# A change to a kernel

A Trainium2 kernel in raw Bass. Each change is traced through the code before it is run; then its result is given, and at the end why.

## The inputs

The reference program's inputs, by name, type and shape:

~~~text
L0_attn_x: float32 [4, 1024, 256]
L0_attn_q_w: float32 [256, 256]
L0_attn_k_w: float32 [256, 256]
L0_attn_v_w: float32 [256, 256]
L0_attn_q_b: float32 [256]
L0_attn_k_b: float32 [256]
L0_attn_v_b: float32 [256]
L0_attn_out_w: float32 [256, 256]
L0_attn_out_b: float32 [256]
L0_ffn_ln1_w: float32 [256]
L0_ffn_ln2_w: float32 [256]
L0_ffn_Wq: float32 [256, 256]
L0_ffn_Wk: float32 [256, 256]
L0_ffn_Wv: float32 [256, 256]
L0_ffn_Wo: float32 [256, 256]
L0_ffn_A: float32 [256, 16]
L0_ffn_B: float32 [16, 1024]
L0_ffn_W_in_base: float32 [1024, 256]
L0_ffn_W_up_base: float32 [1024, 256]
L0_ffn_W_down: float32 [256, 1024]
~~~

## The kernel

This version passes the check below. Parts that the changes do not touch are left out, as marked.

~~~python
from contextlib import ExitStack
import numpy as np
import concourse.bass as bass
from concourse import mybir
F32 = mybir.dt.float32
BF16 = mybir.dt.bfloat16
F32R = mybir.dt.float32r
ALU = mybir.AluOpType
ACT = mybir.ActivationFunctionType
AX = mybir.AxisListType
P = 128
B, S, D = 4, 1024, 256
H, HD = 16, 16
F = 1024
R = 16
KC = D // P
FC = F // P
CH = 512
CT = CH // P
HALVES = S // CH
GH = 4
# ... lines 22 to 24 left out
ST = S // P
VW = 32
# ... lines 27 to 29 left out
SROWS = HD * len(Q_PARTS)
AROWS = SROWS + 2
SETS = 3
SCALE = HD ** -0.5
REPS = P // R
# ... lines 35 to 40 stand in the diff
MASKED = -1e30
class Program:
    def __init__(self, nc, ctx, a, out):
        self.nc, self.ctx, self.a, self.out = nc, ctx, a, out
    def sb(self, name, shape, dt=F32, ctx=None):
        return (ctx or self.ctx).enter_context(self.nc.sbuf_tensor(name, shape, dt))
    def ps(self, name, shape, ctx, dt=F32):
        return ctx.enter_context(self.nc.psum_tensor(name, shape, dt))
    def sem(self, name):
        return self.ctx.enter_context(self.nc.semaphore(name))
def build(nc, a, out):
    with ExitStack() as ctx:
        p = Program(nc, ctx, a, out)
        p.q_scr = [nc.dram_tensor(f"q_scr{n}", (PARTS, B * D, S), BF16, kind="Internal").ap() for n in range(2)]
        p.k_scr = [nc.dram_tensor(f"k_scr{n}", (PARTS, B * D, S), BF16, kind="Internal").ap() for n in range(2)]
        p.v_scr = [nc.dram_tensor(f"v_scr{n}", (GROUPS, S, GH * VW), F32, kind="Internal").ap() for n in range(2)]
        p.att_scr = [nc.dram_tensor(f"att_scr{n}", (GROUPS, S, GD), F32, kind="Internal").ap() for n in range(2)]
        p.u_scr = nc.dram_tensor("u_scr", (B * S, D), F32, kind="Internal").ap()
        p.zT_scr = nc.dram_tensor("zT_scr", (D, B * S), F32, kind="Internal").ap()
        p.ident = p.sb("ident", [P, P])
        p.ident_bf = p.sb("ident_bf", [P, P], BF16)
        p.causal = p.sb("causal", [P, 2, P], BF16)
        p.eps = p.sb("eps", [P, 2])
        p.x_all = p.sb("x_all", [P, B * ST, D])
        p.qa = [p.sb(f"q{s}", [P, GH, S], BF16) for s in range(SETS)]
        p.ka = [p.sb(f"k{s}", [P, GH, S], BF16) for s in range(SETS)]
        p.va = [p.sb(f"v{s}", [P, ST, GH, VW]) for s in range(SETS)]
        p.loaded = [[p.sem(f"loaded{n}_{s}") for s in range(SETS)] for n in range(2)]
        p.waits_apart = p.sem("waits_apart")
# ... lines 70 to 77 stand in the diff
                weights = FfnWeights(p, lasting, passing)
                attention(p, 1, causal=True, behind=weights)
            feed_forward(p, weights)
def constants(p):
    nc = p.nc
    x_rows = [(h * CH, (h + 1) * CH) for h in range(HALVES)] + [(b * S, (b + 1) * S) for b in range(1, B)]
    p.x_in = [p.sem(f"x_in{n}") for n in range(len(x_rows))]
    def load_x(sp, n):
        lo, hi = x_rows[n]
        sp.dma_start(p.x_all[:, lo // P:hi // P, :], p.a["x"][lo:hi, :].rearrange("(t p) c -> p t c", p=P)).then_inc(p.x_in[n], 16)
    p.load_x = load_x
    zeroed, shaped = p.sem("const_zeroed"), p.sem("constants_shaped")
    with nc.Block() as block:
        @block.sync
        def _(sp):
# ... lines 93 to 95 left out
        def _(pool):
            nc.gpsimd.memset(p.ident[:], 0.0).then_inc(zeroed, 1)
            nc.gpsimd.memset(p.ident_bf[:], 0.0).then_inc(zeroed, 1)
            nc.gpsimd.memset(p.causal[:], 0.0).then_inc(zeroed, 1)
# ... lines 100 to 105 left out
            for form, step in ((0, -1), (1, 1)):
                nc.gpsimd.affine_select(out=p.causal[:, form, :], in_=p.causal[:, form, :], compare_op=ALU.is_ge, fill=MASKED, base=0,
                                        pattern=[[step, P]], channel_multiplier=-step).then_inc(shaped, 1)
            pool.wait_ge(shaped, 4)
def wait_apart(p, eng, sem, value):
    eng.wait_ge(sem, value)
    eng.sem_inc(p.waits_apart, 1)
def rows_in(w):
    return w.rearrange("(k p) n -> p k n", p=P)
def load_group(p, sp, layer, g, s):
    rows = bass.ds(g * GD, GD)
    for j in range(len(Q_PARTS)):
        for t, scr, part in ((p.qa[s], p.q_scr[layer], Q_PARTS[j]), (p.ka[s], p.k_scr[layer], K_PARTS[j])):
            sp.dma_start(t[j * HD:(j + 1) * HD, :, :], scr[part, rows, :].rearrange("(h d) t -> d h t", d=HD)).then_inc(p.loaded[layer][s], 16)
    sp.dma_start(p.va[s][:].rearrange("p t h c -> p t (h c)"),
                 p.v_scr[layer][bass.ds(g, 1), :, :].rearrange("o (t p) c -> p (o t) c", p=P)).then_inc(p.loaded[layer][s], 16)
# ... lines 122 to 125 left out
def project_rope(p):
    nc, a = p.nc, p.a
    with ExitStack() as ctx:
        def sb(name, shape, dt=F32):
            return p.sb("r_" + name, shape, dt, ctx)
        def sem(name):
            return p.sem("r_" + name)
        NAMES = ("v", "q", "qr", "k", "kr")
        w = sb("w", [P, len(NAMES), KC, D])
        w_half = [sb(f"w_{n}", [P, len(NAMES), KC, D], F32R) for n in ("hi", "lo")]
        bias = sb("bias", [P, 4, KC])
        vbias = sb("vbias", [P, D])
        cos, sin = sb("cos", [P, S]), sb("sin", [P, S])
        stats = [sb(f"stats{h}", [P, CT, 6]) for h in range(2)]
        mv = [sb(f"mv{h}", [P, CT, 2]) for h in range(2)]
        sd = [sb(f"sd{h}", [P, CT]) for h in range(2)]
        rstd = [sb(f"rstd{h}", [P, CT]) for h in range(2)]
        xn = [sb(f"xn{h}", [P, CT, D]) for h in range(2)]
        xnT = [[sb(f"xnT_{n}{h}", [P, KC, CH], F32R) for n in ("hi", "lo")] for h in range(2)]
# ... lines 145 to 150 left out
        t_ps = p.ps("r_t_ps", [P, KC, CH], ctx)
        pair_ps = [p.ps(f"r_pair_ps{u}", [P, 2, CH], ctx) for u in range(2)]
        v_ps = p.ps("r_v_ps", [P, CT, D], ctx)
# ... lines 154 to 157 left out
        part_done = [sem(f"part{n}_done") for n in range(PARTS)]
        v_done, v_copied, v_ones = sem("v_done"), sem("v_copied"), sem("v_ones")
        ones_set = sem("ones_set")
        parts_free = [sem(f"parts_free{u}") for u in range(2 * KC)]
        vout_free = [sem(f"vout_free{h}") for h in range(2)]
# ... lines 163 to 169 stand in the diff
            return b * UB + (h * UC + u)
        def steps(eng, step):
            with eng.Fori(0, B - 1) as b:
                step((b, 0), (b, 1), (b + 1, 0))
                step((b, 1), (b + 1, 0), (b + 1, 1))
            step((B - 1, 0), (B - 1, 1), None)
            step((B - 1, 1), None, None)
        with nc.Block() as block:
            @block.sync
            def _(sp):
                for u in range(UC):
                    sp.sem_inc(parts_free[u], 16)
                for h in range(HALVES):
                    sp.sem_inc(vout_free[h], 16 * NG)
# ... lines 184 to 186 left out
                def store(b, h):
                    wait_apart(p, sp, v_copied, chunk(b, h) + 2)
                    store_v(sp, p.v_scr[0], b, h, vout[h], vout_free[h])
                    for u in range(UC):
                        m = u % KC
                        scr = (p.q_scr if u < KC else p.k_scr)[0]
                        wait_apart(p, sp, part_done[2], unit(b, h, u) + 1 + AHEAD)
                        sp.dma_start(scr[:, bass.ds(b * D + m * P, P), h * CH:(h + 1) * CH].rearrange("a r t -> r a t"),
# ... lines 195 to 210 left out
            def _(pool):
                def add(b, h, u):
                    k, n = u % 2, unit(b, h, u)
                    pool.wait_ge(cos_done, n + 1)
                    pool.wait_ge(sin_done, n + 1 + AHEAD)
                    pool.wait_ge(rest_done, n + 1)
                    nc.gpsimd.tensor_tensor(t_sum[k][:], t_cos[k][:], t_sin[k][:], ALU.add).then_inc(sum_done, 1)
                def last_part(b, h, u):
                    k = u % 2
                    pool.wait_ge(part_done[1], unit(b, h, u) + 1)
                    nc.gpsimd.tensor_tensor(parts[u][:, 2, :], rest[k][:], parts[u][:, 1, :], ALU.subtract).then_inc(part_done[2], 1)
                def step(this, turned, normed):
                    for u in range(UC):
                        add(*this, u)
# ... lines 225 to 227 left out
                for j in range(len(NAMES)):
                    pool.wait_ge(hi_made, j + 1)
                    nc.gpsimd.tensor_tensor(w_half[1][:, j, :, :], w[:, j, :, :], w_half[0][:, j, :, :].bitcast(F32), ALU.subtract).then_inc(lo_made, 1)
                for h in range(2):
                    nc.gpsimd.memset(vout[h][:], 1.0).then_inc(v_ones, 1)
                pool.wait_ge(v_ones, 2)
# ... lines 234 to 236 left out
                pool.sem_inc(sum_done, AHEAD)
                pool.sem_inc(part_done[2], AHEAD)
                steps(pool, step)
            @block.scalar
            def _(act):
                for j, n in enumerate(NAMES):
                    act.dma_start(w[:, j, :, :], rows_in(a["w_" + n])).then_inc(w_in, 16)
                for t, n in ((bias, "qk_bias"), (vbias, "v_bias"), (cos, "cos"), (sin, "sin")):
                    act.dma_start(t[:], a[n]).then_inc(tables_in, 16)
                def root(b, h):
                    act.wait_ge(mv_done, CT * (chunk(b, h) + 1))
                    nc.scalar.activation(sd[h][:], mv[h][:, :, 1], ACT.Sqrt, bias=p.eps[:, 0:1]).then_inc(sd_done, 1)
                def round_turned(b, h):
                    act.wait_ge(t_done, chunk(b, h) + 1 + AHEAD)
                    nc.scalar.copy(xnT[h][0][:], t_ps[:]).then_inc(hi_done, 1)
                def first_part(b, h, u):
                    k = u % 2
                    act.wait_ge(parts_free[u], 16 * (chunk(b, h) + 1))
                    act.wait_ge(sum_done, unit(b, h, u) + 1 + AHEAD)
                    nc.scalar.copy(parts[u][:, 0, :], t_sum[k][:]).then_inc(part_done[0], 1)
                def second_part(b, h, u):
                    k = u % 2
                    act.wait_ge(rest_done, unit(b, h, u) + 1 + AHEAD)
                    nc.scalar.copy(parts[u][:, 1, :], rest[k][:]).then_inc(part_done[1], 1)
# ... lines 261 to 273 left out
                for j in range(len(NAMES)):
                    nc.scalar.copy(w_half[0][:, j, :, :], w[:, j, :, :]).then_inc(hi_made, 1)
# ... lines 276 to 278 left out
            def _(dve):
                def moments(b, h):
                    n = chunk(b, h)
                    for t in range(CT):
                        nc.vector.bn_stats(stats[h][:, t, :], tile_of(p.x_all, n * CT + t)).then_inc(stats_done, 1)
                    wait_apart(p, dve, stats_done, CT * (n + 1))
                    for t in range(CT):
                        nc.vector.bn_aggr(mv[h][:, t, :], stats[h][:, t, :]).then_inc(mv_done, 1)
                def normalize(b, h):
                    n = chunk(b, h)
                    dve.wait_ge(sd_done, n + 1)
                    nc.vector.reciprocal(rstd[h][:], sd[h][:]).then_inc(rstd_done, 1)
                    dve.wait_ge(rstd_done, n + 1)
                    dve.wait_ge(t_done, n + 1)
                    for t in range(CT):
                        nc.vector.tensor_scalar(xn[h][:, t, :], tile_of(p.x_all, n * CT + t),
                                                mv[h][:, t, 0:1], rstd[h][:, t:t + 1], ALU.subtract, ALU.mult).then_inc(xn_done, 1)
                def rest_turned(b, h):
                    dve.wait_ge(hi_done, chunk(b, h) + 1)
                    nc.vector.tensor_tensor(xnT[h][1][:], t_ps[:], xnT[h][0][:].bitcast(F32), ALU.subtract).then_inc(lo_done, 1)
                def turn_by_angle(b, h, u):
# ... lines 300 to 303 left out
                    nc.vector.scalar_tensor_tensor(t_cos[k][:], pair_ps[k][:, 0, :], bias[:, j, m:m + 1], cos[:, cols],
                                                   ALU.add, ALU.mult).then_inc(cos_done, 1)
                    nc.vector.scalar_tensor_tensor(t_sin[k][:], pair_ps[k][:, 1, :], bias[:, j + 1, m:m + 1], sin[:, cols],
                                                   ALU.add, ALU.mult).then_inc(sin_done, 1)
                def take_rest(b, h, u):
# ... lines 309 to 311 left out
                    nc.vector.tensor_tensor(rest[k][:], t_sum[k][:], parts[u][:, 0, :], ALU.subtract).then_inc(rest_done, 1)
                def step(this, turned, normed):
                    b, h = this
                    dve.wait_ge(v_done, chunk(b, h) + 1)
                    dve.wait_ge(vout_free[h], 16 * NG * (b + 1))
                    nc.vector.tensor_tensor(vout[h][:, :, :, 0:HD], v_ps[:].rearrange("p t (h c) -> p t h c", c=HD),
                                            vbias[:].rearrange("p (h c) -> p h c", c=HD).unsqueeze(1).broadcast_to([P, CT, H, HD]),
                                            ALU.add).then_inc(v_copied, 1)
# ... lines 320 to 350 left out
            def _(pe):
                def turn(b, h):
# ... lines 353 to 355 left out
                    for kc in range(KC):
                        for t in range(CT):
                            last = nc.tensor.transpose(t_ps[:, kc, t * P:(t + 1) * P], xn[h][:, t, kc * P:(kc + 1) * P], p.ident[:])
                    last.then_inc(t_done, 1)
                def step(this, turned, normed):
# ... lines 361 to 364 left out
                    for t in range(CT):
                        for kc in range(KC):
                            for i, (wh, xh) in enumerate(HALF_PAIRS):
                                last = nc.tensor.matmul(v_ps[:, t, :], xnT[h][xh][:, kc, t * P:(t + 1) * P], w_half[wh][:, 0, kc, :],
                                                        start=kc == 0 and i == 0, stop=kc == KC - 1 and i == 2)
                    last.then_inc(v_done, 1)
                    for u in range(UC):
# ... lines 372 to 375 left out
                        for j in range(2):
                            name = 1 + 2 * (u // KC) + j
                            for kc in range(KC):
                                for i, (wh, xh) in enumerate(HALF_PAIRS):
                                    last = nc.tensor.matmul(pair_ps[u % 2][:, j, :], w_half[wh][:, name, kc, m * P:(m + 1) * P], xnT[h][xh][:, kc, :],
# ... lines 381 to 386 left out
def attention(p, layer, causal, behind):
    nc = p.nc
    qa, ka, va, loaded, att_scr = p.qa, p.ka, p.va, p.loaded[layer], p.att_scr[layer]
    with ExitStack() as ctx:
        def sb(name, shape, dt=F32):
            return p.sb(f"a{layer}_" + name, shape, dt, ctx)
        def sem(name):
            return p.sem(f"a{layer}_" + name)
# ... lines 395 to 408 left out
        STEPS = ST * GH
# ... lines 410 to 448 left out
        with nc.Block() as block:
            @block.sync
            def _(sp):
# ... lines 452 to 481 left out
            def _(pool):
                behind.prepare(pool)
            @block.scalar
            def _(act):
# ... lines 486 to 517 left out
            def _(dve):
# ... lines 519 to 523 left out
                def negate(g_of, number, ps):
                    dve.wait_ge(ring_full, number + 1)
                    dve.wait_ge(neg_in, 32 * (g_of + 1))
                    nc.vector.tensor_scalar(neg_max[:, 0, :], ps[0:GH * ST, 0:P], -1.0, None, ALU.mult).then_inc(neg_hi_done, 1)
                    dve.wait_ge(neg_hi_done, g_of + 1)
                    nc.vector.scalar_tensor_tensor(neg_max[:, 1, :], ps[0:GH * ST, 0:P], -1.0, neg_max[:, 0, :],
                                                   ALU.mult, ALU.subtract).then_inc(ring_free, 1)
                def divide(g, number, ps):
# ... lines 532 to 536 left out
                    nc.vector.tensor_tensor(o_out[:], o_t[:, :, 0:HD], rden[:].unsqueeze(2).to_broadcast([P, ST * GH, HD]),
                                            ALU.mult).then_inc(ring_free, 1)
# ... lines 539 to 548 left out
                dve.sem_inc(ring_free, AHEAD)
# ... lines 550 to 561 left out
            def _(pe):
                def score(s, u, number, ps):
# ... lines 564 to 566 left out
                    for lo in range(0, width, CH):
                        hi = min(width, lo + CH)
                        diagonal = causal and hi == width
                        last = nc.tensor.matmul(ps[:, lo:hi], qa[s][0:SROWS, h, qt * P:(qt + 1) * P], ka[s][0:SROWS, h, lo:hi],
                                                start=True, stop=not diagonal)
                    if causal:
                        last = nc.tensor.matmul(ps[:, width - P:width], p.ident_bf[:], p.causal[:, 0, :], start=False, stop=True)
                    last.then_inc(ring_full, 1)
                def turn_max(s, number, ps, read):
                    pe.wait_ge(ring_free, read + AHEAD)
                    pe.wait_ge(ring_free, number + 1)
                    nc.tensor.transpose(ps[0:GH * ST, 0:P], row_max[s][:].rearrange("p h t -> p (h t)"), p.ident[:]).then_inc(ring_full, 1)
                def turn_out(g, number, ps):
                    pe.wait_ge(o_copied, HALVES * (g + 2))
                    pe.wait_ge(ring_free, number + 1)
                    for t in range(ST):
                        last = nc.tensor.transpose(ps[:, t * P:(t + 1) * P], o_sb[:, t * P:(t + 1) * P], p.ident[:])
                    last.then_inc(ring_full, 1)
                def weigh(g, s, kt, c):
                    for bank, lo, hi in banks_of(kt):
                        if bank != c:
                            continue
                        pe.wait_ge(exp_done, EXPS * g + EXPS_UNTIL[kt] + AHEAD)
                        if kt == 0:
                            pe.wait_ge(o_copied, HALVES * g + c + 1)
                        for h in range(GH):
                            last = nc.tensor.matmul(o_ps[h * VW:(h + 1) * VW, lo:hi], va[s][:, kt, h, :], probs[kt % 2][:, h, lo:hi],
                                                    start=kt == 0, stop=kt == (hi // P - 1 if causal else ST - 1))
                        last.then_inc(pv_done, 1)
                def keys_by_queries(g, s, n):
# ... lines 597 to 599 left out
                    for c, lo, hi in banks_of(kt):
# ... lines 601 to 603 left out
                        last = nc.tensor.matmul(s_ps[m % 2][:, lo - c * CH:hi - c * CH], ka[s][0:AROWS, h, kt * P:(kt + 1) * P],
                                                qa[s][0:AROWS, h, lo:hi], start=True, stop=not diagonal)
                        if diagonal:
                            last = nc.tensor.matmul(s_ps[m % 2][:, lo - c * CH:lo - c * CH + P], p.ident_bf[:], p.causal[:, 1, :],
                                                    start=False, stop=True)
                        last.then_inc(s_full, 1)
                def steps(g, s, n0, n1, before, between, after=lambda n: None):
                    for n in range(n0, n1, 2):
# ... lines 612 to 617 left out
                        if causal:
# ... lines 619 to 624 left out
                def body(g, k, i, units):
                    where = {unit: n for n, unit in enumerate(units)}
                    sets = {"score": (k + 1) % SETS, "next": (k + 2) % SETS}
                    def make(inner, kinds):
                        def make_units(n):
                            for unit in units_of(n, inner):
# ... lines 631 to 638 left out
                                else:
                                    if kind == "next" and u == 0:
                                        pe.wait_ge(loaded[sets[kind]], 16 * LOADS * (i + (k + 2) // SETS + 1))
# ... lines 642 to 644 left out
                    steps(g, k, TURN, STEPS, None, make(True, scores), make(True, transposes))
# ... lines 646 to 649 left out
                pe.wait_ge(loaded[0], 16 * LOADS)
# ... lines 651 to 653 left out
                pe.wait_ge(loaded[1], 16 * LOADS)
# ... lines 655 to 663 left out
                steps(g, k, TURN, STEPS, None, lambda n: None)
                for c in range(HALVES):
                    weigh(g, k, ST - 1, c)
                turn_out(g, END, slot(END))
def load_attention(sp, scr, b, h, att, loaded):
    for hg in range(NG):
        sp.dma_start(att[:, :, hg * GD:(hg + 1) * GD],
                     scr[bass.ds(b * NG + hg, 1), h * CH:(h + 1) * CH, :].rearrange("o (t p) c -> p (o t) c", p=P)).then_inc(loaded, 16)
# ... lines 672 to 700 stand in the diff
def project_ffn(p, inputs):
    nc = p.nc
    with ExitStack() as ctx:
        def sb(name, shape, dt=F32):
# ... lines 705 to 717 stand in the diff
        sd = [[sb(f"sd{j}{h}", [P, CT]) for h in range(2)] for j in range(3)]
        rstd = [[sb(f"rstd{j}{h}", [P, CT]) for h in range(2)] for j in range(3)]
        rest = [sb(f"rest{k}", [P, CH]) for k in range(2)]
        parts = [sb(f"parts{k}", [P, PARTS, CH], BF16) for k in range(2 * KC)]
        vout = [sb(f"v{h}", [P, CT, H, VW]) for h in range(2)]
        attT_ps = p.ps("f_attT_ps", [P, KC, CH], ctx)
# ... lines 724 to 730 stand in the diff
        sd_done, rstd_done = [sem(f"sd_done{j}") for j in range(3)], [sem(f"rstd_done{j}") for j in range(3)]
        scaled_done, square_done = sem("scaled_done"), sem("square_done")
        u_done, z_done = sem("u_done"), sem("z_done")
        unit_done, rest_done = sem("unit_done"), sem("rest_done")
        part_done = [sem(f"part{n}_done") for n in range(PARTS)]
        v_done, v_copied = sem("v_done"), sem("v_copied")
# ... lines 737 to 739 left out
        zT_free = [sem(f"zT_free{h}") for h in range(2)]
        UC = 2 * KC
        UB = UC * HALVES
        def chunk(b, h):
            return b * HALVES + h
# ... lines 745 to 752 left out
        with nc.Block() as block:
            @block.sync
            def _(sp):
                def load(b, h):
                    wait_apart(p, sp, att_turned, chunk(b, h) + 1)
                    load_attention(sp, p.att_scr[0], b, h, att[h], att_in[h])
                def step(b, h, ahead):
                    n = chunk(b, h)
                    if ahead:
# ... lines 762 to 768 stand in the diff
                    for i in range(UC):
                        m = i % KC
                        scr = (p.q_scr if i < KC else p.k_scr)[1]
                        wait_apart(p, sp, part_done[2], unit(b, h, i) + 1 + AHEAD)
                        sp.dma_start(scr[:, bass.ds(b * D + m * P, P), h * CH:(h + 1) * CH].rearrange("a r t -> r a t"),
                                     parts[i][:]).then_inc(parts_free[i], 16)
                for i in range(UC):
                    sp.sem_inc(parts_free[i], 16)
                for h in range(2):
                    sp.sem_inc(u_free[h], 16)
                    sp.sem_inc(zT_free[h], 16)
                    sp.sem_inc(vout_free[h], 16 * NG)
# ... lines 781 to 795 left out
                for h in range(2):
                    wait_apart(p, sp, vout_free[h], 16 * NG * (B + 1))
                    wait_apart(p, sp, u_free[h], 16 * (B + 1))
                    wait_apart(p, sp, zT_free[h], 16 * (B + 1))
            @block.gpsimd
            def _(pool):
# ... lines 802 to 809 stand in the diff
                        nc.gpsimd.tensor_tensor(parts[i][:, 2, :], rest[i % 2][:], parts[i][:, 1, :], ALU.subtract).then_inc(part_done[2], 1)
# ... lines 811 to 820 stand in the diff
            def _(act):
                def root(b, h, j):
                    if j < 2:
                        act.wait_ge(mv_done[j], CT * (chunk(b, h) + 1))
                        nc.scalar.activation(sd[j][h][:], mv[j][h][:, :, 1], ACT.Sqrt, bias=p.eps[:, 0:1]).then_inc(sd_done[j], 1)
# ... lines 826 to 828 left out
                def scale_z(b, h):
# ... lines 830 to 832 left out
                    act.wait_ge(z_turned, n + 1)
                    for t in range(CT):
                        nc.scalar.activation(z[h][:, t, :], u[h][:, t, :], ACT.Copy, scale=rstd[2][h][:, t:t + 1]).then_inc(z_done, 1)
                def front_copy(b, h):
                    act.wait_ge(att_turned, chunk(b, h) + 1 + AHEAD)
                    nc.scalar.copy(attT[h][:], attT_ps[:]).then_inc(attT_done, 1)
                def split(b, h, i):
                    k, n = i % 2, unit(b, h, i)
                    act.wait_ge(parts_free[i], 16 * (chunk(b, h) + 1))
                    act.wait_ge(unit_done, n + 1)
                    nc.scalar.copy(parts[i][:, 0, :], unit_ps[k][:]).then_inc(part_done[0], 1)
# ... lines 844 to 854 stand in the diff
                        root(*norms, 1)
                    split(b, h, 0)
                    split(b, h, 1)
                    if norms:
                        root(*norms, 2)
                    split(b, h, 2)
                    if norms:
# ... lines 862 to 868 stand in the diff
                    root(0, 0, j)
                scale_z(0, 0)
                steps(act, step)
            @block.vector
            def _(dve):
                def moments(b, h, j, src, ready):
# ... lines 875 to 881 stand in the diff
                        nc.vector.bn_aggr(mv[j][h][:, t, :], stats[j][h][:, t, :]).then_inc(mv_done[j], 1)
                def invert(b, h, j):
                    n = chunk(b, h)
                    dve.wait_ge(sd_done[j], n + 1)
                    nc.vector.reciprocal(rstd[j][h][:], sd[j][h][:]).then_inc(rstd_done[j], 1)
# ... lines 887 to 893 stand in the diff
                def norm_y(b, h):
                    n = chunk(b, h)
# ... lines 896 to 902 stand in the diff
                    invert(b, h, 1)
                    dve.wait_ge(rstd_done[1], n + 1)
                    nc.vector.tensor_tensor(scaled[h][:], mv[1][h][:, :, 1], rstd[1][h][:], ALU.mult).then_inc(scaled_done, 1)
                    dve.wait_ge(scaled_done, n + 1)
                    nc.vector.tensor_tensor(square[h][:], scaled[h][:], rstd[1][h][:], ALU.mult).then_inc(square_done, 1)
                    dve.wait_ge(u_free[h], 16 * (b + 1))
                    for t in range(CT):
                        nc.vector.tensor_scalar(u[h][:, t, :], tile_of(p.x_all, n * CT + t), mv[1][h][:, t, 0:1],
                                                rstd[1][h][:, t:t + 1], ALU.subtract, ALU.mult).then_inc(u_done, 1)
                def take_rest(b, h, i):
                    k, n = i % 2, unit(b, h, i)
                    dve.wait_ge(part_done[0], n + 1)
                    dve.wait_ge(part_done[2], n + 1)
                    nc.vector.tensor_tensor(rest[k][:], unit_ps[k][:], parts[i][:, 0, :], ALU.subtract).then_inc(rest_done, 1)
# ... lines 917 to 924 stand in the diff
                    take_rest(b, h, 0)
                    if norms:
                        norm_x1(*norms)
                    take_rest(b, h, 1)
                    take_rest(b, h, 2)
                    if norms:
                        invert(*norms, 2)
                    take_rest(b, h, 3)
# ... lines 933 to 939 stand in the diff
                    take_y(0, h)
                norm_y(0, 0)
                moments(0, 0, 1, lambda tile, t: tile_of(p.x_all, tile), x1_done)
                norm_x1(0, 0)
                invert(0, 0, 2)
                dve.wait_ge(v_ones, 2)
                steps(dve, step)
            @block.tensor
            def _(pe):
                def turn(ps, src, done):
                    for kc in range(KC):
                        for t in range(CT):
                            last = nc.tensor.transpose(ps[:, kc, t * P:(t + 1) * P], src[:, t, kc * P:(kc + 1) * P], p.ident[:])
                    last.then_inc(done, 1)
                def turn_att(b, h):
# ... lines 955 to 988 stand in the diff
                pe.sem_inc(att_turned, AHEAD)
                pe.sem_inc(z_turned, AHEAD)
                for h in range(HALVES):
                    turn_att(0, h)
                    project_out(0, h, 1)
                steps(pe, step)
class FfnWeights:
    def __init__(self, p, lasting, passing):
        def sb(name, shape, dt=F32, ctx=lasting):
            return p.sb("g_" + name, shape, dt, ctx)
        self.p = p
        shapes = {"gate": [P, KC, F], "up": [P, KC, F], "down": [P, FC, D], "a": [P, KC, P]}
        self.hi = {n: sb(f"hi_{n}", shape, F32R) for n, shape in shapes.items()}
        self.lo = {n: sb(f"lo_{n}", shape, F32R) for n, shape in shapes.items()}
        self.o = sb("w_o", [P, KC, D])
        self.a = sb("a_rep", [P, KC, REPS, R])
        self.b = sb("b_parts", [P, F], BF16)
        self.att = [sb("att0", [P, CT, D])[:]]
        self.zT = [sb("zT0", [P, KC, CH])[:]]
        self.u = []
        self.chunk_in, self.u_in = ([p.sem(f"g_{n}_in{h}") for h in range(2)] for n in ("chunk", "u"))
        self.ln2 = sb("ln2", [P, KC], F32, passing)
        self.a_in = sb("a_in", [P, KC, R], F32, passing)
        self.masks = sb("masks", [P, PARTS], F32, passing)
        self.whole = sb("whole", [P, KC * F], F32, passing)
        self.b_part = [sb(f"b_part{j}", [P, F], BF16, passing) for j in range(PARTS - 1)] + [self.b]
        self.loaded, self.stepped = p.sem("g_w_loaded"), p.sem("g_w_stepped")
        self.steps = 0
    def prepare(self, pool):
        nc, a, whole = self.p.nc, self.p.a, self.whole
        def step(instruction):
            self.steps += 1
            instruction.then_inc(self.stepped, 1)
            pool.wait_ge(self.stepped, self.steps)
        loads = [(self.o[:], rows_in(a["w_o"])), (self.a_in[:], rows_in(a["a"])), (self.ln2[:], a["ln2"]), (self.masks[:], a["b_masks"])]
        for t, src in loads:
            pool.dma_start(t, src).then_inc(self.loaded, 16)
        pool.wait_ge(self.loaded, 16 * len(loads))
        for j, n in enumerate(("gate", "up", "down")):
            src = rows_in(a["w_" + n])
            pool.dma_start(whole[:].rearrange("p (k n) -> p k n", k=src.shape[1]), src).then_inc(self.loaded, 16)
            pool.wait_ge(self.loaded, 16 * (len(loads) + j + 1))
            if n != "down":
                for kc in range(KC):
                    step(nc.gpsimd.tensor_scalar(whole[:, kc * F:(kc + 1) * F], whole[:, kc * F:(kc + 1) * F], self.ln2[:, kc:kc + 1], None, ALU.mult))
            self.split(step, n, whole[:])
        step(nc.gpsimd.tensor_copy(self.a[:], self.a_in[:].unsqueeze(2).broadcast_to([P, KC, REPS, R])))
        for kc in range(KC):
            step(nc.gpsimd.tensor_scalar(whole[:, kc * P:(kc + 1) * P], self.a[:, kc, :, :].rearrange("p r c -> p (r c)"), self.ln2[:, kc:kc + 1], None, ALU.mult))
        self.split(step, "a", whole[:, 0:KC * P])
        rep, rest, part = whole[:, 0:F], whole[:, F:2 * F], self.b_part
        for j in range(REPS):
            pool.dma_start(rep[j * R:(j + 1) * R, :], a["b"]).then_inc(self.loaded, 16)
        pool.wait_ge(self.loaded, 16 * (len(loads) + 3 + REPS))
        step(nc.gpsimd.tensor_copy(part[0][:], rep))
        step(nc.gpsimd.tensor_tensor(rest, rep, part[0][:], ALU.subtract))
# ... lines 1045 to 1052 left out
    def load_chunk(self, eng, b, h):
        p, n = self.p, b * HALVES + h
        load_attention(eng, p.att_scr[1], b, h, self.att[h], self.chunk_in[h])
        eng.dma_start(self.zT[h], p.zT_scr[:, bass.ds(n * CH, CH)].rearrange("(k p) t -> p k t", p=P)).then_inc(self.chunk_in[h], 16)
# ... lines 1057 to 1059 left out
    def split(self, step, name, whole):
        hi, lo = (t[name][:].rearrange("p k n -> p (k n)") for t in (self.hi, self.lo))
        step(self.p.nc.gpsimd.tensor_copy(hi, whole))
        step(self.p.nc.gpsimd.tensor_tensor(lo, whole, hi.bitcast(F32), ALU.subtract))
    def products(self, name):
        hi, lo = self.hi[name], self.lo[name]
        return ((hi, 0), (hi, 1), (lo, 0))
def feed_forward(p, w):
    nc = p.nc
    with ExitStack() as ctx:
        def sb(name, shape, dt=F32):
            return p.sb("g_" + name, shape, dt, ctx)
        def sem(name):
            return p.sem("g_" + name)
# ... lines 1074 to 1083 left out
        attT = k_set[2][:, 0:KC, :]
# ... lines 1085 to 1088 left out
        att, whole_zT, u, chunk_in = w.att, w.zT, w.u, w.chunk_in
        zT = [[sb(f"zT_{n}{h}", [P, KC, CH], F32R) for n in ("hi", "lo")] for h in range(2)]
        hidden = [sb(f"hidden_{n}", [P, FC, CH], F32R) for n in ("hi", "lo")]
        stats, mv = sb("stats", [P, CT, 6]), sb("mv", [P, CT, 2])
        sd, rstd = sb("sd", [P, CT]), sb("rstd", [P, CT])
# ... lines 1094 to 1100 left out
        z_hi_done, z_lo_done = sem("z_hi_done"), sem("z_lo_done")
# ... lines 1102 to 1109 left out
        def chunk(b, h):
            return b * HALVES + h
# ... lines 1112 to 1117 left out
        with nc.Block() as block:
            @block.sync
            def _(sp):
# ... lines 1121 to 1123 left out
                for h in range(2):
                    sp.sem_inc(result_free[h], 16)
# ... lines 1126 to 1139 left out
            def _(pool):
                def z_lo(b, h):
                    pool.wait_ge(z_hi_done, chunk(b, h) + 1)
                    nc.gpsimd.tensor_tensor(zT[h][1][:], whole_zT[h], zT[h][0][:].bitcast(F32), ALU.subtract).then_inc(z_lo_done, 1)
# ... lines 1144 to 1160 left out
            def _(act):
# ... lines 1162 to 1203 left out
            def _(dve):
# ... lines 1205 to 1252 left out
            def _(pe):
                def turn(b, h):
                    pe.wait_ge(chunk_in[h], 16 * C_LOADS * (b + 1))
                    pe.wait_ge(modh_done, chunk(b, h) + 1)
                    for kc in range(KC):
                        for t in range(CT):
                            last = nc.tensor.transpose(t_ps[:, kc, t * P:(t + 1) * P], att[h][:, t, kc * P:(kc + 1) * P], p.ident[:])
                    last.then_inc(t_done, 1)
                def three(ps, name, cols, sources, start, stop, kc):
                    for j, (weight, half) in enumerate(w.products(name)):
                        last = nc.tensor.matmul(ps, weight[:, kc, cols], sources[half][:, kc, :], start=start and j == 0, stop=stop and j == 2)
                    return last
                def low_rank(b, h):
# ... lines 1266 to 1270 left out
                    for kc in range(KC):
                        last = three(t_ps[:, 1, :], "a", slice(0, P), zT[h], kc == 0, kc == KC - 1, kc)
                    last.then_inc(low_done, 1)
                def step(this, following):
                    b, h = this
                    c = chunk(b, h)
                    for f in range(FC):
# ... lines 1278 to 1286 left out
                        for kc in range(KC):
                            last = three(up_ps[f % 2][:], "up", cols, zT[h], kc == 0, kc == KC - 1, kc)
# ... lines 1289 to 1292 left out
                    for j in range(BANKS):
                        for t in range(j * BT, (j + 1) * BT):
                            for f in range(FC):
                                if t == 0:
                                    pe.wait_ge(hidden_done, c * FC + f + 1 + AHEAD)
                                for i, (weight, half) in enumerate(w.products("down")):
                                    last = nc.tensor.matmul(down_ps[:, t, :], hidden[half][:, f, t * P:(t + 1) * P], weight[:, f, :],
# ... lines 1300 to 1302 left out
                for kc in range(KC):
                    for ko in range(KC):
                        last = nc.tensor.matmul(t_ps[:, kc, 0:P], w.o[:, ko, kc * P:(kc + 1) * P], w.a[:, ko, :, :].rearrange("p r c -> p (r c)"),
# ... lines 1306 to 1311 left out
def constant_arrays():
    half = HD // 2
# ... lines 1314 to 1360 left out
~~~

## The check

Each version is built for the chip and then run in the instruction-level simulator with its race detector on. The run must end, and the outputs must be finite and agree with the reference within bounds. A version can fail by a data race, a semaphore race, a deadlock, NaN or inf, wrong values, a read of memory that it has not written, or a refusal by the build. The simulator fills memory that was never written with NaN and refuses most reads of bytes that still belong to an earlier tile. The race detector takes semaphore waits and drains, with what follows from them, as order. Queue order serves between TensorE's matmuls and transposes, except in the row-tile case below; on another engine it does not order a compute instruction's write after an earlier compute instruction's read, whatever the distance. It also counts as data races, when nothing orders them, two engines on one PSUM bank and 32-partition quadrant, reads included; two matmuls from different row tiles of one tiling mode into one bank and quadrant; and two Pool instructions in which different Q7 cores both read or both write the same 16 partitions, the cores being counted from each operand's start partition. A wait on an engine's compute instruction covers its earlier compute instructions. Most reads of SBUF or PSUM bytes last written under another tensor's name are refused, padding included.

## Change 1, to the kernel above

~~~diff
--- before.py
+++ after.py
@@ -35,6 +35,7 @@
 MOD_PARTS = [0, 1, 0, 2]
 B_PARTS = [0, 1, 0, 1, 2, None, 0, None]
 Q1, Q3 = slice(P // 4, P // 2), slice(3 * P // 4, P)
+HALF_PAIRS = ((0, 0), (0, 1), (1, 0))
 AHEAD = 2
 LN_EPS, RMS_EPS = 1e-5, 1e-6
 MOD_SCALE = 0.1
@@ -70,8 +71,9 @@
         constants(p)
         project_rope(p)
         with ExitStack() as lasting:
-            inputs = ProjectionInputs(p, lasting)
-            attention(p, 0, causal=False, behind=inputs)
+            with ExitStack() as passing:
+                inputs = ProjectionInputs(p, lasting, passing)
+                attention(p, 0, causal=False, behind=inputs)
             project_ffn(p, inputs)
         with ExitStack() as lasting:
             with ExitStack() as passing:
@@ -163,7 +165,6 @@
         UC = 2 * KC
         UB = UC * HALVES
         N_LOADS = 4
-        HALF_PAIRS = ((0, 0), (0, 1), (1, 0))
         def chunk(b, h):
             return b * HALVES + h
         def unit(b, h, u):
@@ -672,29 +673,35 @@
 def tile_of(x, n):
     return x[:, bass.ds(n, 1), :].rearrange("p o c -> p (o c)")
 class ProjectionInputs:
-    def __init__(self, p, lasting):
-        def sb(name, shape):
-            return p.sb("f_" + name, shape, F32, lasting)
+    def __init__(self, p, lasting, passing):
+        def sb(name, shape, dt=F32, ctx=lasting):
+            return p.sb("f_" + name, shape, dt, ctx)
         self.p = p
-        self.w = {n: sb(f"w_{n}", [P, KC, D]) for n in ("out", "q2", "k2", "v2")}
-        self.ln1, self.obias = sb("ln1", [P, KC]), sb("obias", [P, D])
+        self.w_out, self.obias = sb("w_out", [P, KC, D]), sb("obias", [P, D])
+        self.w_half = {n: [sb(f"w_{n}_{half}", [P, KC, D], F32R) for half in ("hi", "lo")] for n in ("q2", "k2", "v2")}
         self.att = [sb(f"att{h}", [P, CT, D]) for h in range(2)]
         self.att_in = [p.sem(f"f_att_in{h}") for h in range(2)]
-        self.loaded, self.scaled = p.sem("f_w_loaded"), p.sem("f_w_scaled")
+        self.whole = {n: sb(f"w_{n}", [P, KC, D], F32, passing) for n in self.w_half}
+        self.ln1 = sb("ln1", [P, KC], F32, passing)
+        self.loaded, self.stepped = p.sem("f_w_loaded"), p.sem("f_w_stepped")
     def prepare(self, pool):
         nc, a = self.p.nc, self.p.a
-        for n, t in self.w.items():
+        pool.dma_start(self.w_out[:], rows_in(a["w_out"])).then_inc(self.loaded, 16)
+        for n, t in self.whole.items():
             pool.dma_start(t[:], rows_in(a["w_" + n])).then_inc(self.loaded, 16)
         pool.dma_start(self.ln1[:], a["ln1"]).then_inc(self.loaded, 16)
         pool.dma_start(self.obias[:], a["out_bias"]).then_inc(self.loaded, 16)
         pool.wait_ge(self.loaded, 16 * 6)
-        done = 0
-        for name in ("q2", "k2", "v2"):
+        STEPS = KC + 2
+        for j, (name, whole) in enumerate(self.whole.items()):
+            hi, lo = self.w_half[name]
             for kc in range(KC):
-                t = self.w[name][:, kc, :]
-                nc.gpsimd.tensor_scalar(t, t, self.ln1[:, kc:kc + 1], None, ALU.mult).then_inc(self.scaled, 1)
-                done += 1
-                pool.wait_ge(self.scaled, done)
+                nc.gpsimd.tensor_scalar(whole[:, kc, :], whole[:, kc, :], self.ln1[:, kc:kc + 1], None, ALU.mult).then_inc(self.stepped, 1)
+            pool.wait_ge(self.stepped, j * STEPS + KC)
+            nc.gpsimd.tensor_copy(hi[:], whole[:]).then_inc(self.stepped, 1)
+            pool.wait_ge(self.stepped, j * STEPS + KC + 1)
+            nc.gpsimd.tensor_tensor(lo[:], whole[:], hi[:].bitcast(F32), ALU.subtract).then_inc(self.stepped, 1)
+            pool.wait_ge(self.stepped, (j + 1) * STEPS)
     def load_first(self, sp):
         for h in range(HALVES):
             load_attention(sp, self.p.att_scr[0], 0, h, self.att[h], self.att_in[h])
@@ -705,13 +712,13 @@
             return p.sb("f_" + name, shape, dt, ctx)
         def sem(name):
             return p.sem("f_" + name)
-        w, obias, att, att_in = inputs.w, inputs.obias, inputs.att, inputs.att_in
+        w_out, w_half, obias, att, att_in = inputs.w_out, inputs.w_half, inputs.obias, inputs.att, inputs.att_in
         attT = [sb(f"attT{h}", [P, KC, CH]) for h in range(2)]
         y = [sb(f"y{h}", [P, CT, D]) for h in range(2)]
-        yn = [sb(f"yn{h}", [P, CT, D]) for h in range(2)]
         u = [sb(f"u{h}", [P, CT, D]) for h in range(2)]
         z = [sb(f"z{h}", [P, CT, D]) for h in range(2)]
         zT = [sb(f"zT{h}", [P, KC, CH]) for h in range(2)]
+        zT_half = [[sb(f"zT_{n}{h}", [P, KC, CH], F32R) for n in ("hi", "lo")] for h in range(2)]
         stats = [[sb(f"stats{j}{h}", [P, CT, 6]) for h in range(2)] for j in range(2)]
         mv = [[sb(f"mv{j}{h}", [P, CT, 2]) for h in range(2)] for j in range(2)]
         scaled, square = [sb(f"scaled{h}", [P, CT]) for h in range(2)], [sb(f"square{h}", [P, CT]) for h in range(2)]
@@ -724,7 +731,7 @@
         zT_ps = p.ps("f_zT_ps", [P, KC, CH], ctx)
         row_ps = p.ps("f_row_ps", [P, CT, D], ctx)
         unit_ps = [p.ps(f"f_unit_ps{k}", [P, CH], ctx) for k in range(2)]
-        v_ones = sem("v_ones")
+        v_ones, z_hi_done, z_lo_done = sem("v_ones"), sem("z_hi_done"), sem("z_lo_done")
         att_turned, attT_done, z_turned, zT_done = sem("att_turned"), sem("attT_done"), sem("z_turned"), sem("zT_done")
         yps_done, y_done, yn_done, x1_done = sem("yps_done"), sem("y_done"), sem("yn_done"), sem("x1_done")
         stats_done, mv_done = [sem(f"stats_done{j}") for j in range(2)], [sem(f"mv_done{j}") for j in range(2)]
@@ -762,7 +769,7 @@
                         load(*ahead)
                     wait_apart(p, sp, u_done, CT * (n + 1))
                     sp.dma_start(p.u_scr[bass.ds(n * CH, CH), :].rearrange("(t p) c -> p t c", p=P), u[h][:]).then_inc(u_free[h], 16)
-                    wait_apart(p, sp, zT_done, n + 2)
+                    wait_apart(p, sp, zT_done, n + 1)
                     sp.dma_start(p.zT_scr[:, bass.ds(n * CH, CH)].rearrange("(k p) t -> p k t", p=P), zT[h][:]).then_inc(zT_free[h], 16)
                     wait_apart(p, sp, v_copied, n + 2)
                     store_v(sp, p.v_scr[1], b, h, vout[h], vout_free[h])
@@ -802,8 +809,8 @@
                 def residual(b, h):
                     for t in range(CT):
                         tile = chunk(b, h) * CT + t
-                        pool.wait_ge(yn_done, tile + 1 + CT * AHEAD)
-                        nc.gpsimd.tensor_tensor(tile_of(p.x_all, tile), tile_of(p.x_all, tile), yn[h][:, t, :], ALU.add).then_inc(x1_done, 1)
+                        pool.wait_ge(yn_done, tile + 1)
+                        nc.gpsimd.tensor_tensor(tile_of(p.x_all, tile), tile_of(p.x_all, tile), y[h][:, t, :], ALU.add).then_inc(x1_done, 1)
                 def last_parts(b, h, units):
                     for i in units:
                         pool.wait_ge(part_done[1], unit(b, h, i) + 1)
@@ -811,10 +818,14 @@
                 def step(b, h, norms, front):
                     if norms:
                         residual(*norms)
+                    pool.wait_ge(zT_free[h], 16 * (b + 1))
+                    pool.wait_ge(z_lo_done, chunk(b, h) + 2)
+                    nc.gpsimd.tensor_tensor(zT[h][:], zT_half[h][0][:].bitcast(F32), zT_half[h][1][:].bitcast(F32), ALU.add).then_inc(zT_done, 1)
                     last_parts(b, h, range(UC))
                 for h in range(2):
                     nc.gpsimd.memset(vout[h][:], 1.0).then_inc(v_ones, 1)
                 pool.sem_inc(part_done[2], AHEAD)
+                pool.sem_inc(x1_done, CT * AHEAD)
                 residual(0, 0)
                 steps(pool, step)
             @block.scalar
@@ -844,11 +855,10 @@
                     act.wait_ge(rest_done, n + 1 + AHEAD)
                     nc.scalar.copy(parts[i][:, 1, :], rest[k][:]).then_inc(part_done[1], 1)
                 def step(b, h, norms, front):
-                    act.wait_ge(zT_free[h], 16 * (b + 1))
-                    act.wait_ge(z_turned, chunk(b, h) + 1 + AHEAD)
-                    nc.scalar.copy(zT[h][:], zT_ps[:]).then_inc(zT_done, 1)
                     if norms:
                         root(*norms, 0)
+                    act.wait_ge(z_turned, chunk(b, h) + 1 + AHEAD)
+                    nc.scalar.copy(zT_half[h][0][:], zT_ps[:]).then_inc(z_hi_done, 1)
                     if front:
                         front_copy(*front)
                     if norms:
@@ -862,7 +872,6 @@
                         scale_z(*norms)
                     split(b, h, 3)
                 act.sem_inc(attT_done, 1)
-                act.sem_inc(zT_done, 1)
                 for h in range(HALVES):
                     front_copy(0, h)
                 for j in range(3):
@@ -875,7 +884,7 @@
                     n = chunk(b, h)
                     for t in range(CT):
                         if ready is not None:
-                            dve.wait_ge(ready, n * CT + t + 1)
+                            dve.wait_ge(ready, n * CT + t + 1 + CT * AHEAD)
                         nc.vector.bn_stats(stats[j][h][:, t, :], src(n * CT + t, t)).then_inc(stats_done[j], 1)
                     wait_apart(p, dve, stats_done[j], CT * (n + 1))
                     for t in range(CT):
@@ -887,7 +896,7 @@
                 def take_y(b, h):
                     n = chunk(b, h)
                     dve.wait_ge(yps_done, n + 1)
-                    dve.wait_ge(yn_done, CT * (n + 1))
+                    dve.wait_ge(x1_done, CT * (n + 1))
                     nc.vector.tensor_tensor(y[h][:], row_ps[:], obias[:].unsqueeze(1).broadcast_to([P, CT, D]), ALU.add).then_inc(y_done, 1)
                     dve.wait_ge(y_done, n + 2)
                     moments(b, h, 0, lambda tile, t: y[h][:, t, :], None)
@@ -896,7 +905,7 @@
                     invert(b, h, 0)
                     dve.wait_ge(rstd_done[0], n + 1)
                     for t in range(CT):
-                        nc.vector.tensor_scalar(yn[h][:, t, :], y[h][:, t, :], mv[0][h][:, t, 0:1], rstd[0][h][:, t:t + 1],
+                        nc.vector.tensor_scalar(y[h][:, t, :], y[h][:, t, :], mv[0][h][:, t, 0:1], rstd[0][h][:, t:t + 1],
                                                 ALU.subtract, ALU.mult).then_inc(yn_done, 1)
                 def norm_x1(b, h):
                     n = chunk(b, h)
@@ -917,8 +926,11 @@
                 def step(b, h, norms, front):
                     if norms:
                         norm_y(*norms)
+                    n = chunk(b, h)
+                    dve.wait_ge(z_hi_done, n + 1)
+                    nc.vector.tensor_tensor(zT_half[h][1][:], zT_ps[:], zT_half[h][0][:].bitcast(F32), ALU.subtract).then_inc(z_lo_done, 1)
+                    if norms:
                         moments(*norms, 1, lambda tile, t: tile_of(p.x_all, tile), x1_done)
-                    n = chunk(b, h)
                     dve.wait_ge(v_done, n + 1)
                     dve.wait_ge(vout_free[h], 16 * NG * (b + 1))
                     nc.vector.tensor_copy(vout[h][:, :, :, 0:HD], row_ps[:].rearrange("p t (h c) -> p t h c", c=HD)).then_inc(v_copied, 1)
@@ -933,7 +945,7 @@
                     if front:
                         take_y(*front)
                 dve.sem_inc(v_copied, 1)
-                dve.sem_inc(yn_done, CT * AHEAD)
+                dve.sem_inc(z_lo_done, 1)
                 dve.sem_inc(y_done, 1)
                 dve.sem_inc(rest_done, AHEAD)
                 for h in range(HALVES):
@@ -955,34 +967,38 @@
                     pe.wait_ge(att_in[h], 16 * NG * (b + 1))
                     pe.wait_ge(attT_done, chunk(b, h) + 1)
                     turn(attT_ps, att[h], att_turned)
-                def by_tokens(srcT, weight, done):
-                    for t in range(CT):
-                        for kc in range(KC):
-                            last = nc.tensor.matmul(row_ps[:, t, :], srcT[:, kc, t * P:(t + 1) * P], weight[:, kc, :],
-                                                    start=kc == 0, stop=kc == KC - 1)
-                    last.then_inc(done, 1)
                 def project_out(b, h, v_before):
                     pe.wait_ge(attT_done, chunk(b, h) + 2)
                     pe.wait_ge(y_done, chunk(b, h) + 1)
                     pe.wait_ge(v_copied, v_before)
-                    by_tokens(attT[h], w["out"], yps_done)
+                    for t in range(CT):
+                        for kc in range(KC):
+                            last = nc.tensor.matmul(row_ps[:, t, :], attT[h][:, kc, t * P:(t + 1) * P], w_out[:, kc, :],
+                                                    start=kc == 0, stop=kc == KC - 1)
+                    last.then_inc(yps_done, 1)
                 def step(b, h, norms, front):
                     n = chunk(b, h)
                     pe.wait_ge(z_done, CT * (n + 1))
-                    pe.wait_ge(zT_done, n + 1)
+                    pe.wait_ge(z_lo_done, n + 1)
                     turn(zT_ps, z[h], z_turned)
                     if front:
                         turn_att(*front)
-                    pe.wait_ge(zT_done, n + 2)
+                    pe.wait_ge(z_lo_done, n + 2)
                     pe.wait_ge(y_done, n + 3 if norms else n + 2)
                     pe.wait_ge(v_copied, n + 1)
-                    by_tokens(zT[h], w["v2"], v_done)
+                    for t in range(CT):
+                        for kc in range(KC):
+                            for j, (wh, zh) in enumerate(HALF_PAIRS):
+                                last = nc.tensor.matmul(row_ps[:, t, :], zT_half[h][zh][:, kc, t * P:(t + 1) * P], w_half["v2"][wh][:, kc, :],
+                                                        start=kc == 0 and j == 0, stop=kc == KC - 1 and j == 2)
+                    last.then_inc(v_done, 1)
                     for i in range(UC):
                         m, name = i % KC, ("q2" if i < KC else "k2")
                         pe.wait_ge(rest_done, unit(b, h, i) + 1)
                         for kc in range(KC):
-                            last = nc.tensor.matmul(unit_ps[i % 2][:], w[name][:, kc, m * P:(m + 1) * P], zT[h][:, kc, :],
-                                                    start=kc == 0, stop=kc == KC - 1)
+                            for j, (wh, zh) in enumerate(HALF_PAIRS):
+                                last = nc.tensor.matmul(unit_ps[i % 2][:], w_half[name][wh][:, kc, m * P:(m + 1) * P], zT_half[h][zh][:, kc, :],
+                                                        start=kc == 0 and j == 0, stop=kc == KC - 1 and j == 2)
                         last.then_inc(unit_done, 1)
                     if front:
                         project_out(*front, n + 2)
~~~

### Trace

1. Hunks in order.
 - HALF_PAIRS moves to module level.
 - `passing` wraps attention 0.
 - ProjectionInputs gains F32R hi/lo weights. The whole weights and ln1 become passing, and `stepped` replaces `scaled`.
 - project_ffn drops yn and adds zT_half, z_hi_done and z_lo_done.
 - SP waits zT_done at n + 1.
 - Pool waits yn_done without the offset, adds y, sums the halves into zT and seeds x1_done with 8.
 - ACT writes hi instead of zT. DVE writes lo, normalizes y in place, and take_y waits on x1_done.
 - PE uses z_lo_done and three products per kc.

2. Names. rope and project_ffn both see the module HALF_PAIRS. The printed users of `inputs.w`, `yn` and `by_tokens` are all replaced. Lines 745-752, which define `steps`, are left out. The prologue (take_y for chunks 0 and 1, norm_y for 0) and the waits imply norms = n + 1 and front = n + 2.

3. prepare. Six loads (w_out, q2, k2, v2, ln1, obias) meet `16 * 6`. STEPS = 4. For j = 0 two scalings give 2, met by the wait at 2; the copy gives 3 and the subtract 4, each awaited. For j = 1 the waits are 6, 7, 8, and for j = 2 they are 10, 11, 12. The two scalings touch disjoint kc. hi is F32R written by a Pool tensor_copy and read as `hi[:].bitcast(F32)`, the form FfnWeights.split already uses. The last wait finishes every access to `whole` before the Block ends, so reuse of the passing bytes meets no pending access, and the new tensors there are written first.

4. Space in project_ffn, bytes per partition, with PARTS taken as 3.
 - Global: ident 512, ident_bf 256, causal 512, eps 8, x_all 32768, qa 24576, ka 24576, va 12288; sum 95496.
 - Lasting: w_out 2048, obias 1024, halves 6 × 2048 = 12288, att 8192; sum 23552.
 - Local: attT, y, u, z, zT at 8192 each = 40960; zT_half 16384; stats 384; mv 128; scaled and square 64; sd 96; rstd 96; rest 4096; parts 4 × 3072 = 12288; vout 16384; sum 90880.

 The total is 209928. The Trainium skill's SBUF page gives about 208 KiB usable, leaving about 2,900 bytes. Rounding some twenty-five small tensors up to 32 bytes costs a few hundred. It fits, though narrowly. In attention 0 the growth is 12 KiB. Its inputs total about 29 KiB, while attention 1 carries FfnWeights, whose hi and lo alone take 50 KiB. PSUM stays at 2 + 2 + 2 + 2 banks.

5. Do zT_ps accesses collide? PE turns chunk n after `pe.wait_ge(z_lo_done, n + 1)`. With the seed 1 that means lo of chunk n - 1 is done: n = 0 passes on the seed, n = 7 needs 8 = 1 + 7. ACT reads after `z_turned` at n + 3 (seed 2 plus n + 1 turns). DVE reads only after `z_hi_done` at n + 1. So PE, ACT and DVE take these banks strictly in turn, as the PSUM page's collision rule requires.

6. Is zT_half overwritten too early? ACT at chunk n writes hi[h], last used at n - 2.
 - PE: the turn of n follows all matmuls of n - 2 and n - 1 in its queue, so z_turned covers them.
 - DVE's lo of n - 1 is ahead of that turn through z_lo_done.
 - Pool's sum of n - 2 has no direct wait. The route is this: ACT has passed split(n - 1, 3), which needs rest_done for unit 4(n - 1) + 3. DVE made that after `dve.wait_ge(part_done[2], ...)` at 4n, which with seed 2 means Pool finished unit 4(n - 1) + 1. That subtract follows the sum of n - 1 on Pool, and a wait covers earlier instructions. For n = 2 the wait is 8, meaning six Pool parts, units 0 to 5; unit 5 is in chunk 1, after the sum of chunk 1.

 DVE's lo write waits for z_hi_done, hence inherits all of this.

7. Pool's sum. `z_lo_done` at n + 2 is seed 1 plus n + 1, so lo of this chunk is complete and hi with it. `zT_free[h]` at 16(b + 1) is the SP seed for b = 0 and the store of n - 2 afterwards. SP then waits zT_done n + 1, and Pool is its only source now that ACT's seed is gone: 1 at the first store, 8 at the last. All operands are SBUF, fp32 views, with the same 128 partitions.

8. In-place y. take_y's write of y is awaited (y_done n + 2). bn_stats reads it, and `wait_apart(p, dve, stats_done[j], CT * (n + 1))` ends those reads before norm_y overwrites y. Input and output tiles coincide exactly. Pool's residual waits yn_done at tile + 1; the seed of 8 and the offset vanished together. For the next writer, take_y waits `x1_done` at 4(n + 1): n = 0 needs 4 and n = 1 needs 8, both from the seed 8. n = 2 needs 12, so residual of chunk 0 has read y0. n = 7 needs 32 = 8 + 24, residuals 0 to 5. Then moments 1 waits 4n + t + 1 + 8, which names exactly the x1 tile. No other printed wait uses x1_done.

9. Can the new order deadlock? Step n on each engine:
 - ACT: root(n + 1, 0) depends on take_y(n + 1), done in DVE step n - 1 or the prologue. It then waits for the turn of n.
 - PE: the turn needs z_done, from ACT's scale_z in step n - 1 or the prologue, and lo of n - 1.
 - DVE: norm_y(n + 1) needs only ACT's root, then lo needs hi, then moments 1 needs Pool's residual.
 - Pool: residual(n + 1) comes first, needing yn_done from norm_y, so it does not stand behind the sum. The sum then needs lo and SP's store of n - 2.
 - SP's step n - 2 needs u_done and zT_done of n - 2, both older.
 - PE's v matmul needs lo of n, and y_done n + 3 (seed 1, chunks 0 to n + 1).
 - ACT's front_copy follows PE's turn_att, placed before PE's wait on z_lo n + 2. root 1 follows moments 1, which precedes DVE's v_done wait.

 No edge returns. In the last step norms and front are None; `n` is set outside the `if`, and lo, sum and stores still run.

10. Matmuls. v: stationary zT_half [128, 128], moving w_half [128, 256], both F32R. Units: stationary [128, 128], moving [128, 512], one bank. start is only at kc = 0, j = 0 and stop at kc = 1, j = 2. In row_ps two token tiles share a bank, but the t groups run one after the other, so clearing the bits affects only a finished sum. The pairs are hi·hi, hi·lo, lo·hi, the pattern rope uses for its own F32R halves; only lo·lo is dropped. zT = hi + lo keeps z nearly whole for the later stage.

11. Semaphore sources. z_hi_done comes from ACT only, z_lo_done from DVE only, zT_done and x1_done from Pool only. Each wait names a count one source reaches in order.

12. Weighing. Nothing printed fails. The riskiest new access is Pool's read of zT_half, closed two chunks later by `dve.wait_ge(part_done[2], n + 1)` in take_rest. The remaining doubts are the 3 KiB of space and the unseen lines. The forecast is that the version passes.

Verdict before the run: it passes the check (chance of passing: 84 in 100).

### Result

The version passed the check.

## Why change 1 passed

A near version failed with a data race:

~~~text
PsumBankConflict: PSUM bank conflict (core 0): DVE READ(f_zT_ps) and the earlier Activation READ(f_zT_ps) both use PSUM bank 2, partitions 0-31, and nothing orders them: the earlier instruction is Activation instruction #1162 and engine DVE is only synchronized with Activation instructions through #1161.
Prior Instruction I-6392 : ACT TensorCopy wait:S[f_zT_free0]>=R[Activation_tmp_6389] out=[dt.float32@f_zT0_set:[[1024, 128], [1, 1024]]] in=[dt.float32@f_zT_ps_set:[[1024, 128], [1, 1024]]]  update:S[f_zT_done]++1
[cut]
~~~

From that version to this one:

~~~diff
--- before.py
+++ after.py
@@ -770,5 +770,5 @@
                     wait_apart(p, sp, u_done, CT * (n + 1))
                     sp.dma_start(p.u_scr[bass.ds(n * CH, CH), :].rearrange("(t p) c -> p t c", p=P), u[h][:]).then_inc(u_free[h], 16)
-                    wait_apart(p, sp, zT_done, n + 2)
+                    wait_apart(p, sp, zT_done, n + 1)
                     sp.dma_start(p.zT_scr[:, bass.ds(n * CH, CH)].rearrange("(k p) t -> p k t", p=P), zT[h][:]).then_inc(zT_free[h], 16)
                     wait_apart(p, sp, v_copied, n + 2)
@@ -819,4 +819,7 @@
                     if norms:
                         residual(*norms)
+                    pool.wait_ge(zT_free[h], 16 * (b + 1))
+                    pool.wait_ge(z_lo_done, chunk(b, h) + 2)
+                    nc.gpsimd.tensor_tensor(zT[h][:], zT_half[h][0][:].bitcast(F32), zT_half[h][1][:].bitcast(F32), ALU.add).then_inc(zT_done, 1)
                     last_parts(b, h, range(UC))
                 for h in range(2):
@@ -857,6 +860,4 @@
                     act.wait_ge(z_turned, chunk(b, h) + 1 + AHEAD)
                     nc.scalar.copy(zT_half[h][0][:], zT_ps[:]).then_inc(z_hi_done, 1)
-                    act.wait_ge(zT_free[h], 16 * (b + 1))
-                    nc.scalar.copy(zT[h][:], zT_ps[:]).then_inc(zT_done, 1)
                     if front:
                         front_copy(*front)
@@ -872,5 +873,4 @@
                     split(b, h, 3)
                 act.sem_inc(attT_done, 1)
-                act.sem_inc(zT_done, 1)
                 for h in range(HALVES):
                     front_copy(0, h)
@@ -980,5 +980,4 @@
                     n = chunk(b, h)
                     pe.wait_ge(z_done, CT * (n + 1))
-                    pe.wait_ge(zT_done, n + 1)
                     pe.wait_ge(z_lo_done, n + 1)
                     turn(zT_ps, z[h], z_turned)
~~~

The near version broke at `zT_ps`, in bank 2. In the near version ACT read it twice: once for `zT_half[h][0]`, incrementing `z_hi_done`, then again after `act.wait_ge(zT_free[h], 16 * (b + 1))` for `zT`. DVE's `tensor_tensor(zT_half[h][1][:], zT_ps[:], ...)` waited only on `z_hi_done`, so nothing ordered it against the second read. The message names that pair: the prior copy writes `f_zT0`, is Activation #1162, and DVE is synchronized only through #1161, likely the hi copy.

The deciding rule is the checker's, reads included. The Trainium skill's PSUM page agrees: ScalarE and VectorE reading one bank and quadrant together raise `PSUM_COLLISION` and mostly return wrong data.

This version drops ACT's second read. Pool, which cannot access PSUM, builds `zT` from the SBUF halves after `pool.wait_ge(z_lo_done, chunk(b, h) + 2)`. ACT now reads `zT_ps` once, DVE's `dve.wait_ge(z_hi_done, n + 1)` covers that read, and PE's `pe.wait_ge(z_lo_done, n + 1)` holds the next turn behind DVE. A chip run of either version: not run.

The trace in hindsight. The forecast was right. Step 5 decided it: one ACT read, one DVE read and the next turn are chained by `z_turned`, `z_hi_done` and `z_lo_done`. Step 12 ranked Pool's read of `zT_half` as riskiest; the near run points to `zT_ps` instead, which step 5 had already closed. No step's conclusion proved false; only step 12's "two chunks later" is loose, since by step 6's count `take_rest` of the same chunk already covers the sum.

Step 2 inferred `norms` and `front` from left-out `steps`, on which steps 8 and 9 lean; step 4 took PARTS as 3. The pass settles, for the build and simulator, the fit within space, the absence of deadlock and the value bounds; it settles nothing about the chip.

To carry over. When a second engine is added as a reader of a PSUM bank, check that its wait covers the first engine's last read there, not just the one whose result it needs, because two reads also collide.
